# Moving the input-row, head-row and last-pad loads from the sync queue to the scalar queue, paced by the evictions

A Trainium2 kernel in raw Bass, reviewed for correctness before it was run.

## The reference

~~~python
import numpy as np
import jax
import jax.numpy as jnp
def _softmax(x, axis=-1):
    return jax.nn.softmax(x, axis=axis)
def _gelu(x):
    return jax.nn.gelu(x, approximate=True)
def _silu(x):
    return jax.nn.silu(x)
def _sigmoid(x):
    return jax.nn.sigmoid(x)
def _layernorm(x, axis=-1, eps=1e-5):
    m = jnp.mean(x, axis=axis, keepdims=True)
    v = jnp.var(x, axis=axis, keepdims=True)
    return (x - m) / jnp.sqrt(v + eps)
def _scatter_add(tgt, idx, src, axis=0):
    return tgt.at[idx].add(src)
def _segment_sum(src, seg, n):
    return jax.ops.segment_sum(src, seg, n)
kernel_name = 'mk_conv_preact_d2_conv_nchw8_71512b'
def setup_inputs(seed: int = 0):
    np.random.seed(seed)
    _w = jnp.asarray
    def _rec_inputs():
        import jax
        import jax.numpy as jnp
        _gk = jax.random.key(seed)
        x = -9.629e-05 + 1 * jax.random.normal(jax.random.fold_in(_gk, 1), (8, 8, 1024, 1024), jnp.float32)
        return x
    x = _rec_inputs()
    def _L0_conv_setup():
        import jax, jax.numpy as jnp
        import numpy as np
        import math
        B, C_IN, C_OUT = (32, 8, 8)
        H, W = (1024, 1024)
        KH, KW = (3, 3)
        STRIDE = 1
        PAD = 1
        key = jax.random.key(seed)
        k1, k2, k3 = jax.random.split(key, 3)
        stdv = math.sqrt(1.0 / (C_IN * KH * KW))
        x = jax.random.normal(k1, (B, C_IN, H, W), dtype=jnp.float32)
        weight = jax.random.uniform(k2, (C_OUT, C_IN, KH, KW), dtype=jnp.float32, minval=-stdv, maxval=stdv)
        bias = jax.random.uniform(k3, (C_OUT,), dtype=jnp.float32, minval=-stdv, maxval=stdv)
        return {'input': x, 'weight': weight, 'bias': bias}
    _L0_conv_all = _L0_conv_setup()
    _L0_conv_in = {k: v for k, v in _L0_conv_all.items() if k in ('weight', 'bias', )}
    del _L0_conv_all
    def _L1_conv_setup():
        import jax, jax.numpy as jnp
        import numpy as np
        key = jax.random.key(seed)
        k1, k2, k3 = jax.random.split(key, 3)
        x = jax.random.normal(k1, (16, 8, 1024, 1024), dtype=jnp.float32)
        weight = jax.random.normal(k2, (8, 8, 3, 3), dtype=jnp.float32) * 0.1
        bias = jax.random.normal(k3, (8,), dtype=jnp.float32) * 0.1
        return {'x': x, 'weight': weight, 'bias': bias}
    _L1_conv_all = _L1_conv_setup()
    _L1_conv_in = {k: v for k, v in _L1_conv_all.items() if k in ('weight', 'bias', )}
    del _L1_conv_all
    return {
        "x": x,
        "L0_conv_weight": _L0_conv_in["weight"],
        "L0_conv_bias": _L0_conv_in["bias"],
        "L1_conv_weight": _L1_conv_in["weight"],
        "L1_conv_bias": _L1_conv_in["bias"],
    }
def reference(x, L0_conv_weight, L0_conv_bias, L1_conv_weight, L1_conv_bias):
    import jax
    import jax.numpy as jnp
    def _L0_conv_ref(input, weight, bias):
        import jax, jax.numpy as jnp
        import numpy as np
        import math
        B, C_IN, C_OUT = (32, 8, 8)
        H, W = (1024, 1024)
        KH, KW = (3, 3)
        STRIDE = 1
        PAD = 1
        out = jax.lax.conv_general_dilated(input, weight, window_strides=(STRIDE, STRIDE), padding=[(PAD, PAD), (PAD, PAD)], dimension_numbers=('NCHW', 'OIHW', 'NCHW'))
        return out + bias[None, :, None, None]
    def _L1_conv_ref(x, weight, bias):
        import jax, jax.numpy as jnp
        import numpy as np
        out = jax.lax.conv_general_dilated(x, weight, window_strides=(1, 1), padding=((1, 1), (1, 1)), dimension_numbers=('NCHW', 'OIHW', 'NCHW'))
        return out + bias[None, :, None, None]
    def _gn(v, G=4, eps=1e-5):
        B_, C_, H_, W_ = v.shape
        g = v.reshape(B_, G, C_ // G, H_, W_)
        m = jnp.mean(g, axis=(2, 3, 4), keepdims=True)
        s = jnp.var(g, axis=(2, 3, 4), keepdims=True)
        return ((g - m) / jnp.sqrt(s + eps)).reshape(v.shape)
    def _ln_c(v, eps=1e-6):
        m = jnp.mean(v, axis=1, keepdims=True)
        s = jnp.var(v, axis=1, keepdims=True)
        return (v - m) / jnp.sqrt(s + eps)
    def _ln_t(v, eps=1e-5):
        m = jnp.mean(v, axis=-1, keepdims=True)
        s = jnp.var(v, axis=-1, keepdims=True)
        return (v - m) / jnp.sqrt(s + eps)
    def _to_tokens(v):
        B_, C_, H_, W_ = v.shape
        return v.reshape(B_, C_, H_ * W_).transpose(0, 2, 1)
    def _from_tokens(t, like):
        B_, C_, H_, W_ = like.shape
        return t.transpose(0, 2, 1).reshape(B_, C_, H_, W_)
    x = x + _L0_conv_ref(_gn(x), L0_conv_weight, L0_conv_bias)
    x = x + _L1_conv_ref(_gn(x), L1_conv_weight, L1_conv_bias)
    return x
_drawn_inputs = setup_inputs
def setup_inputs(seed=0):
    import zlib
    import numpy as np
    out = dict(_drawn_inputs(seed))
    spreads = {}
    factors = {}
    for name, (base, spread) in spreads.items():
        noise = np.random.default_rng([zlib.crc32(name.encode()), seed]).standard_normal(out[name].shape)
        drawn = base * np.exp(spread * noise) if base else spread * noise
        out[name] = jnp.asarray(drawn.astype(out[name].dtype))
    for name, factor in factors.items():
        out[name] = (out[name] * factor).astype(out[name].dtype)
    return out
~~~

## The kernel before

This version passed the check below.

~~~python
from contextlib import ExitStack
import concourse.bass as bass
from concourse import mybir
F32 = mybir.dt.float32
ALU = mybir.AluOpType
ACT = mybir.ActivationFunctionType
AX_X = mybir.AxisListType.X
P = 128
CH = 8
IMAGES = 8
SIDE = 1024
GROUPS = 4
GROUP_CH = CH // GROUPS
GROUP_SIZE = GROUP_CH * SIDE * SIDE
EPS = 1e-5
BANK = 512
KW = 3
ROWS = P // CH
HALF = P // 2
TILE = P // 4
BLOCKS = SIDE // ROWS
UNITS = BLOCKS // 2
TRIP = 4
TRIPS = UNITS // TRIP
SLOTS = 2 * TRIP
LAST_SLOT = SLOTS - 1
PASSES = 2 * IMAGES
WHOLE, SPLIT = range(2)
HALVES = SIDE // BANK
RING = 4
EVICTS = 3
FREE = 6
STAT_ROWS = 256
STATS = CH * SIDE // STAT_ROWS
STAT_SLOTS = 4
STAT_PARTS = STAT_ROWS * SIDE // P // BANK
PER_GROUP = STATS * STAT_PARTS // GROUPS
MID_PARTS = UNITS * 2 * HALVES
STAT_UNITS = sorted(list(range(0, 60, 2)) + [31, 33])
STAT_AHEAD = 2
assert len(STAT_UNITS) == STATS
MEETS_WHOLE = ((2, 0, 0, 2), (3, 0, 1, 1), (4, 0, 2, 0), (5, 1, 3, 0), (6, 2, 3, 0), (7, 3, 3, 0))
MEETS_MAIN = ((0, 0, 2, 0), (1, 1, 3, 0), (2, 2, 3, 0), (3, 3, 3, 0))
MEETS_ABOVE = ((2, 0, 0, 2), (3, 0, 1, 1))
BANDS = 2 * 2 * (len(MEETS_WHOLE) + len(MEETS_MAIN) + len(MEETS_ABOVE))
def stat_at(g):
    return [i for i in range(STATS) if STAT_UNITS[i] == g]
def conv_preact_blocks(nc: bass.Bass, x: bass.AP, taps: bass.AP, bias_in: bass.AP,
                       group_sums: bass.AP, out: bass.AP):
    mid = nc.dram_tensor("mid_dram", (IMAGES, SIDE * CH, SIDE), F32).ap()
    x_rows = x.rearrange("n c h w -> (n c h) w")
    x_by_row = x.rearrange("n c h w -> h n c w")
    out_by_row = out.rearrange("n c h w -> h n c w")
    with ExitStack() as ctx:
        def sb(name, shape, dt=F32):
            return ctx.enter_context(nc.sbuf_tensor(name, shape, dt))
        def sem(name):
            return ctx.enter_context(nc.semaphore(name))
        x_tile = sb("x_tile", [P, SLOTS, SIDE + 2])
        out_tile = sb("out_tile", [P, RING, 2, SIDE])
        stat_tile = sb("stat_tile", [P, STAT_SLOTS, STAT_PARTS * BANK])
        head = sb("head", [P, SIDE])
        pad_row = sb("pad_row", [P, SIDE])
        zeros = sb("zeros", [P, SIDE])
        one = sb("one", [P, TILE])
        ones = sb("ones", [P, SLOTS, 2])
        band = sb("band", [P, 2, 2, KW, TILE])
        ident = sb("ident", [P, 2, TILE])
        is_first = sb("is_first", [P, 1])
        is_above = sb("is_above", [P, 1])
        same_group = sb("same_group", [P, P])
        bias_col = sb("bias_col", [P, 2])
        own_group = sb("own_group", [P, GROUPS])
        mid_group = sb("mid_group", [P, GROUPS])
        average = sb("average", [P, P])
        wts = sb("wts", [P, 2, KW, TILE])
        plain = sb("plain", [P, KW, TILE])
        bias = sb("bias", [P, 1])
        bn_x = sb("bn_x", [P, STATS * STAT_PARTS, 6])
        bn_mid = sb("bn_mid", [P, MID_PARTS, 6])
        mv_x = sb("mv_x", [P, GROUPS, 2])
        mv_mid = sb("mv_mid", [P, 2])
        share = sb("share", [P, GROUPS])
        mean = sb("mean", [P, GROUPS])
        shift = sb("shift", [P, GROUPS])
        var = sb("var", [P, GROUPS])
        root = sb("root", [P, GROUPS])
        rstd = sb("rstd", [P, GROUPS])
        newton = sb("newton", [P, GROUPS])
        picked = sb("picked", [P, 2, GROUPS])
        own_mean = sb("own_mean", [P, 1])
        own_rstd = sb("own_rstd", [P, 1])
        taken = sb("taken", [P, 1])
        above = sb("above", [P, 1])
        conv = ctx.enter_context(nc.psum_tensor("conv", [P, 2, 2, SIDE], F32))
        setup_loaded = sem("setup_loaded")
        SETUP = 16 * (BANDS + 2)
        bands_zeroed = sem("bands_zeroed")
        constants = sem("constants")
        CONSTANTS = 1 + 6 + 2 + 2
        rows_loaded = [sem(f"rows_loaded{s}") for s in range(SLOTS)]
        head_loaded, last_pad_loaded = sem("head_loaded"), sem("last_pad_loaded")
        stored = [sem(f"stored{s}") for s in range(RING)]
        stat_loaded = [sem(f"stat_loaded{s}") for s in range(STAT_SLOTS)]
        stat_used = sem("stat_used")
        unit_begun, results_seen = sem("unit_begun"), sem("results_seen")
        sums_begun, rows_wanted = sem("sums_begun"), sem("rows_wanted")
        half_added, conv_done = sem("half_added"), sem("conv_done")
        evicted, mid_taken = sem("evicted"), sem("mid_taken")
        mean_share, mean_summed = sem("mean_share"), sem("mean_summed")
        var_share, var_summed, var_read = sem("var_share"), sem("var_summed"), sem("var_read")
        root_done = sem("root_done")
        mean_known, pad_row_filled = sem("mean_known"), sem("pad_row_filled")
        taken_known, bias_summed = sem("taken_known"), sem("bias_summed")
        pads_written, wts_ready = sem("pads_written"), sem("wts_ready")
        chain = sem("chain")
        def units_through(n, g):
            return 2 * UNITS * n + (g + 1)
        def blocks_through(n, g):
            return 16 * (2 * TRIPS * n + (g // TRIP + 1))
        def stores_before(n, g):
            return 32 * (2 * UNITS // RING * n + g // RING)
        def evicts_through(n, g, parts):
            return EVICTS * 2 * UNITS * n + (EVICTS * g + parts + FREE)
        block = ctx.enter_context(nc.Block())
        @block.sync
        def _(sp):
            def load_stat(n, i, used):
                s = i % STAT_SLOTS
                if used is not None:
                    sp.wait_ge(stat_used, used)
                    sp.sem_inc(rows_wanted)
                sp.dma_start(stat_tile[:, s],
                             x_rows[bass.ds((n * STATS + i) * STAT_ROWS, STAT_ROWS), :]
                             .rearrange("(p a) w -> p (a w)", p=P)).then_inc(stat_loaded[s], 16)
            def rows_of(layer, n, first, rows):
                if layer == 0:
                    return x_by_row[first:first + rows, bass.ds(n, 1)].rearrange("r n c w -> r (n c) w")
                return mid[bass.ds(n, 1), CH * first:CH * (first + rows), :] \
                    .rearrange("n a w -> (n a) w")
            def load_block(layer, n, b):
                first = ROWS * b + 1
                rows = ROWS - 1 if b == BLOCKS - 1 else ROWS
                sp.dma_start(x_tile[0:CH * rows, b % SLOTS, 1:SIDE + 1],
                             rows_of(layer, n, first, rows)).then_inc(rows_loaded[b % SLOTS], 16)
            def load_head(layer, n):
                sp.dma_start(head[P - CH:P, :], rows_of(layer, n, 0, 1)).then_inc(head_loaded, 16)
            def load_last_pad(layer, n):
                sp.wait_ge(pad_row_filled, 2 * n + (layer + 1))
                sp.sem_inc(rows_wanted)
                sp.dma_start(x_tile[P - CH:P, LAST_SLOT, 1:SIDE + 1], pad_row[0:CH, :]) \
                    .then_inc(last_pad_loaded, 16)
            def image(n, last_image):
                for g in range(2 * UNITS):
                    layer, u = divmod(g, UNITS)
                    if not last_image:
                        for i in stat_at(g):
                            load_stat(n + 1, i, STATS * n + (STATS + i + 1 - STAT_SLOTS))
                    sp.wait_ge(conv_done, units_through(n, g))
                    sp.sem_inc(rows_wanted)
                    if g == UNITS:
                        for s in range(RING):
                            sp.wait_ge(stored[s], stores_before(n, UNITS + s))
                            sp.sem_inc(rows_wanted)
                    if g == UNITS - TRIP:
                        for s in range(RING):
                            sp.wait_ge(stored[s], stores_before(n, UNITS - TRIP - RING + s))
                            sp.sem_inc(rows_wanted)
                    if u == 0:
                        if layer == 0:
                            sp.wait_ge(stored[0], stores_before(n, RING))
                            sp.sem_inc(rows_wanted)
                            load_head(1, n)
                        elif not last_image:
                            load_head(0, n + 1)
                    def load(to, of):
                        at = g + to
                        if at // UNITS < 2:
                            load_block(at // UNITS, n, 2 * (at % UNITS) + of)
                        elif not last_image:
                            load_block(0, n + 1, 2 * (at % UNITS) + of)
                    if (g + TRIP - 1) % UNITS == UNITS - 1:
                        load_last_pad(layer, n)
                        load(TRIP, 0)
                        sp.wait_ge(last_pad_loaded, 32 * n + 16 * (layer + 1))
                        sp.sem_inc(rows_wanted)
                        load(TRIP - 1, 1)
                    else:
                        load(TRIP - 1, 1)
                        load(TRIP, 0)
            for i in range(STAT_SLOTS):
                load_stat(0, i, None)
            for i in range(STAT_SLOTS, STATS):
                load_stat(0, i, i + 1 - STAT_SLOTS)
                if i == STATS - STAT_SLOTS:
                    load_head(0, 0)
                    for b in range(LAST_SLOT):
                        load_block(0, 0, b)
            with sp.Fori(0, IMAGES - 1) as n:
                image(n, False)
            image(IMAGES - 1, True)
            for s in range(RING):
                sp.wait_ge(stored[s], stores_before(IMAGES - 1, 2 * UNITS + s))
                sp.sem_inc(rows_wanted)
        @block.gpsimd
        def _(pool):
            pool.memset(ident[:, :, :], 0.0)
            pool.memset(is_first[:, :], 0.0)
            pool.memset(is_above[:, :], 0.0)
            pool.memset(average[:, :], 1.0 / P)
            pool.memset(one[:, :], 1.0).then_inc(constants, 1)
            made = [1]
            def alone(instruction):
                made[0] += 1
                instruction.then_inc(constants, 1)
                pool.wait_ge(constants, made[0])
            pool.wait_ge(constants, 1)
            for h in range(2):
                part = slice(HALF * h, HALF * (h + 1))
                alone(pool.affine_select(ident[part, WHOLE], one[part, :], [[-1, TILE]],
                                         ALU.is_equal, 0.0, -3 * CH, 1))
                for q, moved in ((2 * h, CH), (2 * h + 1, -3 * CH)):
                    part = slice(TILE * q, TILE * (q + 1))
                    alone(pool.affine_select(ident[part, SPLIT], one[part, :], [[-1, TILE]],
                                             ALU.is_equal, 0.0, moved, 1))
            part = slice(P - TILE, P)
            alone(pool.affine_select(is_first[part, :], one[part, 0:1], [[0, 1]],
                                     ALU.is_ge, 0.0, -3 * CH, 1))
            alone(pool.affine_select(is_above[part, :], one[part, 0:1], [[0, 1]],
                                     ALU.is_ge, 0.0, 3 * CH - 1, -1))
            pool.wait_ge(setup_loaded, SETUP)
            alone(pool.tensor_scalar(own_group[:, :], same_group[:, 0:CH:GROUP_CH],
                                     float(ROWS * GROUP_CH), 0.0, ALU.mult, ALU.add))
            alone(pool.tensor_scalar(mid_group[:, :], same_group[:, 0:CH:GROUP_CH],
                                     float(ROWS * GROUP_CH * GROUPS), 0.0, ALU.mult, ALU.add))
            def store(n, g, i):
                layer, u = divmod(g, UNITS)
                row = ROWS * (2 * u + i)
                if layer == 0:
                    to = mid[bass.ds(n, 1), CH * row:CH * (row + ROWS), :].rearrange("n a w -> (n a) w")
                else:
                    to = out_by_row[row:row + ROWS, bass.ds(n, 1)].rearrange("r n c w -> r (n c) w")
                pool.wait_ge(evicted, evicts_through(n, g, EVICTS if i else 1))
                pool.sem_inc(results_seen)
                pool.dma_start(to, out_tile[:, g % RING, i]).then_inc(stored[g % RING], 16)
            with pool.Fori(0, IMAGES) as n:
                for g in range(2 * UNITS):
                    if g % UNITS == 0:
                        pool.wait_ge(mean_known, 2 * n + (g // UNITS + 1))
                        pool.sem_inc(results_seen)
                        pool.tensor_scalar(pad_row[0:CH, :], zeros[0:CH, :], own_mean[0:CH, 0:1],
                                           None, ALU.add).then_inc(pad_row_filled, 1)
                    for i in range(2):
                        store(n, g, i)
        @block.scalar
        def _(act):
            act.dma_start(bias_col[:, :], bias_in).then_inc(setup_loaded, 16)
            act.dma_start(same_group[:, :], group_sums[:, 0, :]).then_inc(setup_loaded, 16)
            act.sem_inc(evicted, FREE)
            act.wait_ge(bands_zeroed, 1)
            def load_taps(layer, kind, start, met):
                r, lo, hi, tap = met
                act.dma_start(band[start + CH * r:start + CH * (r + 1), layer, kind, :,
                                   CH * lo:CH * (hi + 1)],
                              taps[layer, :, :, CH * tap:CH * (tap + hi - lo + 1)]) \
                   .then_inc(setup_loaded, 16)
            for layer in range(2):
                for h in range(2):
                    for met in MEETS_WHOLE:
                        load_taps(layer, WHOLE, HALF * h, met)
                    for met in MEETS_MAIN:
                        load_taps(layer, SPLIT, HALF * h, met)
                    for met in MEETS_ABOVE:
                        load_taps(layer, SPLIT, HALF * h + TILE, met)
            def evict(n, g, first_image):
                layer, u = divmod(g, UNITS)
                slot, parity = g % RING, g % 2
                act.wait_ge(conv_done, units_through(n, g))
                if g >= RING or not first_image:
                    act.wait_ge(stored[slot], stores_before(n, g))
                if layer == 0 and u >= RING:
                    act.wait_ge(mid_taken, UNITS * n + (u - RING + 1))
                if layer == 1 and u < RING:
                    act.wait_ge(mid_taken, UNITS * n + (UNITS + u - RING + 1))
                act.activation(out_tile[:, slot, 0], conv[:, parity, 0], ACT.Identity,
                               bias=bias[:, 0:1]).then_inc(evicted, 1)
                act.activation(out_tile[HALF:P, slot, 1], conv[0:HALF, parity, 1], ACT.Identity,
                               bias=bias[0:HALF, 0:1]).then_inc(evicted, 1)
                act.activation(out_tile[0:HALF, slot, 1], conv[HALF:P, parity, 1], ACT.Identity,
                               bias=bias[HALF:P, 0:1]).then_inc(evicted, 1)
            def image(n, first_image):
                for layer in range(2):
                    act.wait_ge(var_read, 2 * n + (layer + 1))
                    act.activation(root[:, :], var[:, :], ACT.Sqrt).then_inc(root_done, 1)
                    act.wait_ge(wts_ready, 2 * n + (layer + 1))
                    for u in range(UNITS):
                        evict(n, layer * UNITS + u, first_image)
            image(0, True)
            with act.Fori(1, IMAGES) as n:
                image(n, False)
        @block.tensor
        def _(pe):
            def sums(p):
                pe.wait_ge(evicted, EVICTS * UNITS * p + (FREE - EVICTS))
                pe.wait_ge(mean_share, p + 1)
                pe.sem_inc(unit_begun)
                nc.tensor.matmul(conv[:, 0, 0, 0:GROUPS], average[:, :], share[:, :], start=True,
                                 stop=True).then_inc(mean_summed, 1)
                pe.wait_ge(var_share, p + 1)
                pe.sem_inc(unit_begun)
                nc.tensor.matmul(conv[:, 0, 0, 0:GROUPS], average[:, :], share[:, :], start=True,
                                 stop=True).then_inc(var_summed, 1)
                pe.wait_ge(taken_known, p + 1)
                pe.sem_inc(unit_begun)
                for j in range(P // TILE):
                    for kw in range(KW):
                        last = nc.tensor.matmul(
                            conv[TILE * j:TILE * (j + 1), 0, 0, GROUPS:GROUPS + 1],
                            plain[0:HALF, kw], taken[0:HALF, :],
                            start=(kw == 0), stop=(kw == KW - 1))
                last.then_inc(bias_summed, 1)
            def rows_of(first, rows, slot, c, kw):
                at = c * BANK + kw
                return x_tile[first:first + rows, slot, at:at + BANK]
            def columns_of(parity, i, quarter, c):
                column = TILE * ((quarter + 2 * i) % 4)
                return conv[column:column + TILE, parity, i, c * BANK:(c + 1) * BANK]
            def whole(parity, j, c, kw):
                for i in range(2):
                    for h in range(2):
                        part = slice(HALF * h, HALF * (h + 1))
                        nc.tensor.matmul(columns_of(parity, i, 2 * h + 1, c), wts[part, WHOLE, kw],
                                         rows_of(HALF * h, HALF, 2 * j + i, c, kw),
                                         start=(kw == 0), stop=(kw == KW - 1))
            def split(parity, j, c, kw):
                first, end = c == 0 and kw == 0, c == 1 and kw == KW - 1
                for i in range(2):
                    slot = 2 * j + i
                    for h in range(2):
                        part = slice(HALF * h, HALF * h + TILE)
                        nc.tensor.matmul(columns_of(parity, i, 2 * h, c), wts[part, SPLIT, kw],
                                         rows_of(HALF * h, TILE, slot, c, kw), start=first, stop=end)
                        q = 1 if h else 3
                        part = slice(TILE * q, TILE * (q + 1))
                        above = slot if h else (slot - 1) % SLOTS
                        last = nc.tensor.matmul(columns_of(parity, i, 2 * h, 1 - c),
                                                wts[part, SPLIT, kw],
                                                rows_of(TILE * q, TILE, above, 1 - c, kw),
                                                start=first, stop=end)
                return last
            def convolve(p, t, j):
                parity = j % 2
                for i in range(2):
                    pe.wait_ge(rows_loaded[2 * j + i], 16 * (TRIPS * p + t) + 16)
                pe.wait_ge(evicted, EVICTS * (UNITS * p + TRIP * t) + (EVICTS * (j - 1) + FREE))
                pe.sem_inc(unit_begun)
                whole(parity, j, 0, 0)
                split(parity, j, 0, 0)
                whole(parity, j, 0, 1)
                split(parity, j, 0, 1)
                whole(parity, j, 0, 2)
                split(parity, j, 0, 2).then_inc(half_added, 1)
                whole(parity, j, 1, 0)
                pe.wait_ge(half_added, UNITS * p + TRIP * t + (j + 1))
                pe.sem_inc(unit_begun)
                split(parity, j, 1, 0)
                whole(parity, j, 1, 1)
                split(parity, j, 1, 1)
                whole(parity, j, 1, 2)
                last = split(parity, j, 1, 2)
                last.then_inc(conv_done, 1)
            pe.wait_ge(setup_loaded, SETUP)
            pe.wait_ge(constants, CONSTANTS)
            with pe.Fori(0, PASSES) as p:
                sums(p)
                pe.wait_ge(pads_written, p + 1)
                pe.wait_ge(wts_ready, p + 1)
                pe.sem_inc(unit_begun)
                with pe.Fori(0, TRIPS) as t:
                    for j in range(TRIP):
                        convolve(p, t, j)
        @block.vector
        def _(dve):
            AT_START, FOR_IMAGE = 1, 26
            begun, steps = [0], [0]
            def after_all(instruction):
                steps[0] += 1
                return instruction.then_inc(chain, 1)
            def wait_for_all():
                dve.wait_ge(chain, begun[0] + steps[0])
            def take_x(n, i, turn):
                s = i % STAT_SLOTS
                dve.wait_ge(stat_loaded[s], 16 * (n * (STATS // STAT_SLOTS) + turn))
                for q in range(STAT_PARTS):
                    last = dve.bn_stats(bn_x[:, i * STAT_PARTS + q, :],
                                        stat_tile[:, s, q * BANK:(q + 1) * BANK])
                last.then_inc(stat_used, 1)
            def take_mid(n, u):
                for i in range(2):
                    dve.wait_ge(evicted, evicts_through(n, u, EVICTS if i else 1))
                    for h in range(HALVES):
                        last = dve.bn_stats(bn_mid[:, (2 * u + i) * HALVES + h, :],
                                            out_tile[:, u % RING, i, h * BANK:(h + 1) * BANK])
                last.then_inc(mid_taken, 1)
            def mean_shares(layer):
                if layer == 0:
                    for g in range(GROUPS):
                        last = dve.bn_aggr(mv_x[:, g, :],
                                           bn_x[:, g * PER_GROUP:(g + 1) * PER_GROUP, :]
                                           .rearrange("p a b -> p (a b)"))
                    after_all(last)
                    wait_for_all()
                    dve.tensor_copy(share[:, :], mv_x[:, :, 0]).then_inc(mean_share, 1)
                else:
                    after_all(dve.bn_aggr(mv_mid[:, :], bn_mid[:, :, :].rearrange("p a b -> p (a b)")))
                    wait_for_all()
                    dve.tensor_scalar(share[:, :], mid_group[:, :], mv_mid[:, 0:1], None, ALU.mult) \
                       .then_inc(mean_share, 1)
            def var_shares(p, layer):
                dve.wait_ge(mean_summed, p + 1)
                after_all(dve.tensor_copy(mean[:, :], conv[:, 0, 0, 0:GROUPS]))
                wait_for_all()
                if layer == 0:
                    after_all(dve.tensor_tensor(shift[:, :], mv_x[:, :, 0], mean[:, :], ALU.subtract))
                else:
                    after_all(dve.tensor_scalar(shift[:, :], mean[:, :], mv_mid[:, 0:1], None,
                                                ALU.subtract))
                wait_for_all()
                after_all(dve.tensor_tensor(shift[:, :], shift[:, :], shift[:, :], ALU.mult))
                wait_for_all()
                if layer == 0:
                    dve.tensor_tensor(share[:, :], shift[:, :], mv_x[:, :, 1], ALU.add) \
                       .then_inc(var_share, 1)
                else:
                    dve.scalar_tensor_tensor(share[:, :], shift[:, :], mv_mid[:, 1:2],
                                             mid_group[:, :], ALU.add, ALU.mult) \
                       .then_inc(var_share, 1)
            def variance(p):
                dve.wait_ge(var_summed, p + 1)
                dve.tensor_scalar(var[:, :], conv[:, 0, 0, 0:GROUPS], EPS, None, ALU.add) \
                   .then_inc(var_read, 1)
            def make_weights(p, layer):
                dve.tensor_tensor(picked[:, 0], own_group[:, :], mean[:, :], ALU.mult)
                dve.wait_ge(root_done, p + 1)
                after_all(dve.reciprocal(rstd[:, :], root[:, :]))
                wait_for_all()
                dve.tensor_reduce(own_mean[:, :], picked[:, 0], AX_X, ALU.add).then_inc(mean_known, 1)
                after_all(dve.tensor_tensor(newton[:, :], rstd[:, :], rstd[:, :], ALU.mult))
                wait_for_all()
                after_all(dve.tensor_tensor(newton[:, :], newton[:, :], var[:, :], ALU.mult))
                wait_for_all()
                dve.tensor_scalar(taken[:, :], own_mean[:, :], -1.0, None, ALU.mult)
                after_all(dve.tensor_scalar(newton[:, :], newton[:, :], -0.5, 1.5, ALU.mult, ALU.add))
                wait_for_all()
                after_all(dve.tensor_tensor(rstd[:, :], rstd[:, :], newton[:, :], ALU.mult))
                wait_for_all()
                after_all(dve.tensor_tensor(picked[:, 1], own_group[:, :], rstd[:, :], ALU.mult))
                wait_for_all()
                after_all(dve.tensor_reduce(own_rstd[:, :], picked[:, 1], AX_X, ALU.add))
                wait_for_all()
                dve.tensor_scalar(plain[:, :, :], band[:, layer, WHOLE], own_rstd[:, 0:1], None,
                                  ALU.mult).then_inc(taken_known, 1)
                after_all(dve.tensor_scalar(wts[:, :, :, :], band[:, layer], own_rstd[:, 0:1], None,
                                            ALU.mult))
                wait_for_all()
                dve.tensor_tensor(wts[:, :, 1], wts[:, :, 1], ident[:, :], ALU.add)
            def write_pads(p):
                part = slice(P - TILE, P)
                dve.tensor_tensor(above[:, :], own_mean[:, :], is_above[:, :], ALU.mult)
                dve.tensor_scalar(x_tile[:, :, 0:SIDE + 2:SIDE + 1], ones[:, :, :],
                                  own_mean[:, 0:1], None, ALU.mult)
                after_all(dve.engine_nop())
                wait_for_all()
                dve.wait_ge(head_loaded, 16 * (p + 1))
                dve.tensor_scalar(x_tile[part, LAST_SLOT, 1:SIDE + 1], head[part, :],
                                  is_first[part, 0:1], above[part, 0:1], ALU.mult, ALU.add) \
                   .then_inc(pads_written, 1)
            def make_bias(p, layer):
                dve.wait_ge(bias_summed, p + 1)
                dve.tensor_scalar(bias[:, :], conv[:, 0, 0, GROUPS:GROUPS + 1],
                                  bias_col[:, layer:layer + 1], None, ALU.add).then_inc(wts_ready, 1)
            def sums_of(n, layer):
                p = 2 * n + layer
                mean_shares(layer)
                var_shares(p, layer)
                variance(p)
                make_weights(p, layer)
                write_pads(p)
                make_bias(p, layer)
            def image(n, last_image):
                begun[0] = FOR_IMAGE * n + AT_START
                steps[0] = 0
                dve.wait_ge(stat_used, STATS * n + STATS)
                dve.sem_inc(sums_begun)
                sums_of(n, 0)
                for g in range(2 * UNITS):
                    if g == UNITS:
                        dve.wait_ge(mid_taken, UNITS * n + UNITS)
                        dve.sem_inc(sums_begun)
                        sums_of(n, 1)
                    if g < UNITS:
                        take_mid(n, g)
                    if not last_image:
                        for i in stat_at(g - STAT_AHEAD):
                            take_x(n + 1, i, i // STAT_SLOTS + 1)
                assert steps[0] == FOR_IMAGE, steps
            after_all(dve.memset(band[:, :, :, :, :], 0.0))
            wait_for_all()
            dve.engine_nop().then_inc(bands_zeroed, 1)
            dve.memset(head[:, :], 0.0)
            dve.memset(zeros[:, :], 0.0)
            dve.memset(ones[:, :, :], 1.0)
            with dve.Fori(0, STATS // STAT_SLOTS) as k:
                for s in range(STAT_SLOTS):
                    dve.wait_ge(stat_loaded[s], 16 * (k + 1))
                    for q in range(STAT_PARTS):
                        last = dve.bn_stats(
                            bn_x[:, bass.ds(k * (STAT_SLOTS * STAT_PARTS) + (s * STAT_PARTS + q), 1), :]
                            .rearrange("p a b -> p (a b)"),
                            stat_tile[:, s, q * BANK:(q + 1) * BANK])
                    last.then_inc(stat_used, 1)
            dve.wait_ge(setup_loaded, SETUP)
            dve.wait_ge(constants, CONSTANTS)
            with dve.Fori(0, IMAGES - 1) as n:
                image(n, False)
            image(IMAGES - 1, True)
def _taps(weight, np):
    return np.transpose(np.asarray(weight)[:, :, ::-1, :], (1, 3, 2, 0)).reshape(CH, KW, -1)
def _group_sums(np):
    channel, row = np.arange(P) % CH, np.arange(P) // CH
    same = (channel[:, None] // GROUP_CH) == (channel[None, :] // GROUP_CH)
    inner = (row >= 1) & (row <= ROWS - 2)
    parts = (same / (ROWS * GROUP_CH), same * inner[:, None] / GROUP_SIZE,
             same * (row == 0)[:, None] / GROUP_SIZE,
             same * (row == ROWS - 1)[:, None] / GROUP_SIZE)
    return np.ascontiguousarray(np.stack(parts, axis=1), dtype=np.float32)
def kernel(x, L0_conv_weight, L0_conv_bias, L1_conv_weight, L1_conv_bias):
    import numpy as np
    import concourse.bacc as bacc
    from concourse.bass_utils import run_bass_kernel_spmd
    biases = np.stack([np.asarray(L0_conv_bias), np.asarray(L1_conv_bias)], axis=1)
    arrays = {
        "x_dram": np.ascontiguousarray(x),
        "taps_dram": np.ascontiguousarray(np.stack([_taps(L0_conv_weight, np),
                                                    _taps(L1_conv_weight, np)])),
        "bias_dram": np.ascontiguousarray(np.tile(biases, (ROWS, 1))),
        "group_sums_dram": _group_sums(np),
    }
    nc = bacc.Bacc("TRN2", target_bir_lowering=False, num_devices=1)
    args = [nc.dram_tensor(name, a.shape, mybir.dt.from_np(a.dtype), kind="ExternalInput").ap()
            for name, a in arrays.items()]
    out = nc.dram_tensor("out_dram", (IMAGES, CH, SIDE, SIDE), F32, kind="ExternalOutput").ap()
    conv_preact_blocks(nc, *args, out)
    result = run_bass_kernel_spmd(nc, [arrays], core_ids=[0])
    return result.results[0]["out_dram"]
~~~

## The change

The loads of convolution input blocks, the head row and the bottom pad row move from the sync engine's queue to the scalar engine's queue. Each is issued right after the eviction whose `conv_done` wait already shows that the `x_tile` slots are free. The sync queue keeps only the statistics loads, those for the next image paced by `conv_done` and `stat_used`, so neither stream holds up the other. The first head row and the first seven blocks are requested at start-up, directly after the tap loads, instead of behind the statistics pass.

~~~diff
--- before.py
+++ after.py
@@ -103,9 +103,10 @@
         stored = [sem(f"stored{s}") for s in range(RING)]
         stat_loaded = [sem(f"stat_loaded{s}") for s in range(STAT_SLOTS)]
         stat_used = sem("stat_used")
         unit_begun, results_seen = sem("unit_begun"), sem("results_seen")
-        sums_begun, rows_wanted = sem("sums_begun"), sem("rows_wanted")
+        sums_begun = sem("sums_begun")
+        rows_wanted, rows_asked = sem("rows_wanted"), sem("rows_asked")
         half_added, conv_done = sem("half_added"), sem("conv_done")
         evicted, mid_taken = sem("evicted"), sem("mid_taken")
         mean_share, mean_summed = sem("mean_share"), sem("mean_summed")
         var_share, var_summed, var_read = sem("var_share"), sem("var_summed"), sem("var_read")
@@ -132,77 +133,22 @@
                     sp.sem_inc(rows_wanted)
                 sp.dma_start(stat_tile[:, s],
                              x_rows[bass.ds((n * STATS + i) * STAT_ROWS, STAT_ROWS), :]
                              .rearrange("(p a) w -> p (a w)", p=P)).then_inc(stat_loaded[s], 16)
-            def rows_of(layer, n, first, rows):
-                if layer == 0:
-                    return x_by_row[first:first + rows, bass.ds(n, 1)].rearrange("r n c w -> r (n c) w")
-                return mid[bass.ds(n, 1), CH * first:CH * (first + rows), :] \
-                    .rearrange("n a w -> (n a) w")
-            def load_block(layer, n, b):
-                first = ROWS * b + 1
-                rows = ROWS - 1 if b == BLOCKS - 1 else ROWS
-                sp.dma_start(x_tile[0:CH * rows, b % SLOTS, 1:SIDE + 1],
-                             rows_of(layer, n, first, rows)).then_inc(rows_loaded[b % SLOTS], 16)
-            def load_head(layer, n):
-                sp.dma_start(head[P - CH:P, :], rows_of(layer, n, 0, 1)).then_inc(head_loaded, 16)
-            def load_last_pad(layer, n):
-                sp.wait_ge(pad_row_filled, 2 * n + (layer + 1))
-                sp.sem_inc(rows_wanted)
-                sp.dma_start(x_tile[P - CH:P, LAST_SLOT, 1:SIDE + 1], pad_row[0:CH, :]) \
-                    .then_inc(last_pad_loaded, 16)
-            def image(n, last_image):
-                for g in range(2 * UNITS):
-                    layer, u = divmod(g, UNITS)
-                    if not last_image:
-                        for i in stat_at(g):
-                            load_stat(n + 1, i, STATS * n + (STATS + i + 1 - STAT_SLOTS))
-                    sp.wait_ge(conv_done, units_through(n, g))
+            def image(n):
+                for i in range(STATS):
+                    sp.wait_ge(conv_done, units_through(n, STAT_UNITS[i] - 1) if STAT_UNITS[i] else
+                               2 * UNITS * n + 1)
                     sp.sem_inc(rows_wanted)
-                    if g == UNITS:
-                        for s in range(RING):
-                            sp.wait_ge(stored[s], stores_before(n, UNITS + s))
-                            sp.sem_inc(rows_wanted)
-                    if g == UNITS - TRIP:
-                        for s in range(RING):
-                            sp.wait_ge(stored[s], stores_before(n, UNITS - TRIP - RING + s))
-                            sp.sem_inc(rows_wanted)
-                    if u == 0:
-                        if layer == 0:
-                            sp.wait_ge(stored[0], stores_before(n, RING))
-                            sp.sem_inc(rows_wanted)
-                            load_head(1, n)
-                        elif not last_image:
-                            load_head(0, n + 1)
-                    def load(to, of):
-                        at = g + to
-                        if at // UNITS < 2:
-                            load_block(at // UNITS, n, 2 * (at % UNITS) + of)
-                        elif not last_image:
-                            load_block(0, n + 1, 2 * (at % UNITS) + of)
-                    if (g + TRIP - 1) % UNITS == UNITS - 1:
-                        load_last_pad(layer, n)
-                        load(TRIP, 0)
-                        sp.wait_ge(last_pad_loaded, 32 * n + 16 * (layer + 1))
-                        sp.sem_inc(rows_wanted)
-                        load(TRIP - 1, 1)
-                    else:
-                        load(TRIP - 1, 1)
-                        load(TRIP, 0)
+                    load_stat(n + 1, i, STATS * n + (STATS + i + 1 - STAT_SLOTS))
             for i in range(STAT_SLOTS):
                 load_stat(0, i, None)
             for i in range(STAT_SLOTS, STATS):
                 load_stat(0, i, i + 1 - STAT_SLOTS)
-                if i == STATS - STAT_SLOTS:
-                    load_head(0, 0)
-                    for b in range(LAST_SLOT):
-                        load_block(0, 0, b)
             with sp.Fori(0, IMAGES - 1) as n:
-                image(n, False)
-            image(IMAGES - 1, True)
+                image(n)
             for s in range(RING):
                 sp.wait_ge(stored[s], stores_before(IMAGES - 1, 2 * UNITS + s))
-                sp.sem_inc(rows_wanted)
         @block.gpsimd
         def _(pool):
             pool.memset(ident[:, :, :], 0.0)
             pool.memset(is_first[:, :], 0.0)
@@ -271,9 +217,57 @@
                     for met in MEETS_MAIN:
                         load_taps(layer, SPLIT, HALF * h, met)
                     for met in MEETS_ABOVE:
                         load_taps(layer, SPLIT, HALF * h + TILE, met)
-            def evict(n, g, first_image):
+            def rows_of(layer, n, first, rows):
+                if layer == 0:
+                    return x_by_row[first:first + rows, bass.ds(n, 1)].rearrange("r n c w -> r (n c) w")
+                return mid[bass.ds(n, 1), CH * first:CH * (first + rows), :] \
+                    .rearrange("n a w -> (n a) w")
+            def load_block(layer, n, b):
+                first = ROWS * b + 1
+                rows = ROWS - 1 if b == BLOCKS - 1 else ROWS
+                act.dma_start(x_tile[0:CH * rows, b % SLOTS, 1:SIDE + 1],
+                             rows_of(layer, n, first, rows)).then_inc(rows_loaded[b % SLOTS], 16)
+            def load_head(layer, n):
+                act.dma_start(head[P - CH:P, :], rows_of(layer, n, 0, 1)).then_inc(head_loaded, 16)
+            def load_last_pad(layer, n):
+                act.wait_ge(pad_row_filled, 2 * n + (layer + 1))
+                act.sem_inc(rows_asked)
+                act.dma_start(x_tile[P - CH:P, LAST_SLOT, 1:SIDE + 1], pad_row[0:CH, :]) \
+                    .then_inc(last_pad_loaded, 16)
+            def load_next(n, g, last_image):
+                layer, u = divmod(g, UNITS)
+                if g == UNITS:
+                    for s in range(RING):
+                        act.wait_ge(stored[s], stores_before(n, UNITS + s))
+                        act.sem_inc(rows_asked)
+                if g == UNITS - TRIP:
+                    for s in range(RING):
+                        act.wait_ge(stored[s], stores_before(n, UNITS - TRIP - RING + s))
+                        act.sem_inc(rows_asked)
+                if layer == 1 and u == 0 and not last_image:
+                    load_head(0, n + 1)
+                if layer == 0 and u == RING:
+                    act.wait_ge(stored[0], stores_before(n, RING))
+                    act.sem_inc(rows_asked)
+                    load_head(1, n)
+                def load(to, of):
+                    at = g + to
+                    if at // UNITS < 2:
+                        load_block(at // UNITS, n, 2 * (at % UNITS) + of)
+                    elif not last_image:
+                        load_block(0, n + 1, 2 * (at % UNITS) + of)
+                if (g + TRIP - 1) % UNITS == UNITS - 1:
+                    load_last_pad(layer, n)
+                    load(TRIP, 0)
+                    act.wait_ge(last_pad_loaded, 32 * n + 16 * (layer + 1))
+                    act.sem_inc(rows_asked)
+                    load(TRIP - 1, 1)
+                else:
+                    load(TRIP - 1, 1)
+                    load(TRIP, 0)
+            def evict(n, g, first_image, last_image):
                 layer, u = divmod(g, UNITS)
                 slot, parity = g % RING, g % 2
                 act.wait_ge(conv_done, units_through(n, g))
                 if g >= RING or not first_image:
@@ -287,18 +281,23 @@
                 act.activation(out_tile[HALF:P, slot, 1], conv[0:HALF, parity, 1], ACT.Identity,
                                bias=bias[0:HALF, 0:1]).then_inc(evicted, 1)
                 act.activation(out_tile[0:HALF, slot, 1], conv[HALF:P, parity, 1], ACT.Identity,
                                bias=bias[HALF:P, 0:1]).then_inc(evicted, 1)
-            def image(n, first_image):
+                load_next(n, g, last_image)
+            def image(n, first_image=False, last_image=False):
                 for layer in range(2):
                     act.wait_ge(var_read, 2 * n + (layer + 1))
                     act.activation(root[:, :], var[:, :], ACT.Sqrt).then_inc(root_done, 1)
                     act.wait_ge(wts_ready, 2 * n + (layer + 1))
                     for u in range(UNITS):
-                        evict(n, layer * UNITS + u, first_image)
-            image(0, True)
-            with act.Fori(1, IMAGES) as n:
-                image(n, False)
+                        evict(n, layer * UNITS + u, first_image, last_image)
+            load_head(0, 0)
+            for b in range(LAST_SLOT):
+                load_block(0, 0, b)
+            image(0, first_image=True)
+            with act.Fori(1, IMAGES - 1) as n:
+                image(n)
+            image(IMAGES - 1, last_image=True)
         @block.tensor
         def _(pe):
             def sums(p):
                 pe.wait_ge(evicted, EVICTS * UNITS * p + (FREE - EVICTS))
~~~

## The check

The check is the build for the chip, then a run in the instruction-level simulator with its race detector on. The run must end, and the outputs must be finite and agree with the reference within bounds. The ways it can end:

A. it passes
B. a data race: two accesses to the same memory (SBUF, PSUM or DRAM) that nothing orders, a PSUM bank conflict among them
C. a semaphore race: a wait that different increments can meet, or an increment or clear that is not ordered with a wait and can change what the wait sees
D. deadlock or hang: instructions wait on each other for ever, whether the build finds the cycle, the simulator stops, or the run times out
E. NaN or inf turns up in an output or on the way
F. wrong values: finite, but they differ from the reference by more than the check allows
G. a read of memory that was never written or still holds another tile's data, or an access out of bounds
H. the build refuses the kernel: no space, an operand or instruction that the hardware rules do not allow, or a check of the builder such as low-precision accumulation
I. the chip stops the program with an error

## The review, before the run

**`x_tile` slots in steady state.** `load_next(n, g)` follows `act.wait_ge(conv_done, units_through(n, g))` in the same queue. It refills slots (2g-1)%8 and 2g%8. Unit g was the last reader of both, and slot 2g+1 is left alone for unit g+1. The DMA follows three activations, but it needs only the wait ahead of them and none of their results. This is safe provided the queue issues in order past that wait.

**`rows_loaded` counts.** Each slot gets eight loads of 16 per pass. PE waits for `16 * (TRIPS * p + t) + 16`. Blocks 0 to 6 of the next pass are issued at u = 28 to 31, and block 7 at u = 0. The counts match.

**Reads of `mid`.** At g = 28 ACT waits for `stores_before(n, 24 + s)`, so units 0 to 23 are stored. Loads at g = 28 to 31 reach row 112 at most, which lies in unit 3. At g = 32 it waits for every layer-0 store. `load_head(1, n)` moved to u = 4 and waits for unit 0's store, a value the eviction already required. Safe.

**`pad_row` and the last pad.** `pad_row_filled` reaches 2n+layer+1 at unit 0 of the pass. `last_pad_loaded` is awaited before block 63 is issued, so `rows_loaded[7]` implies the pad has landed. Safe.

**Deadlock.** Unit u needs loads from `load_next(u-3)` and `load_next(u-4)`, and those need only earlier convolutions. At g = 28 and g = 32 Pool can finish the awaited stores without anything further from ACT. Sync's statistics loads wait on `conv_done` of a unit before the one where DVE consumes them (STAT_UNITS+2), and on `stat_used` four slots back. No cycle was found.

**Loop bounds.** ACT runs image 0, then 1 to 6, then 7. Sync runs 0 to 6, loading n+1. Both are right. The final `stored` waits reach 4096, which equals 128 units × 32. The dropped `sem_inc` there has no reader.

**`head` after start-up.** It is rewritten after `conv_done` of a unit in the same pass. That unit ran after `pads_written`, so `write_pads` has already read the old row. Safe.

**`head` at start-up: the least trusted place.** DVE runs:
- `dve.engine_nop().then_inc(bands_zeroed, 1)`
- `dve.memset(head[:, :], 0.0)`

The memset comes after the increment and covers all 128 partitions, including 120 to 127.

ACT now runs `act.wait_ge(bands_zeroed, 1)`, the 48 tap DMAs, and then `load_head(0, 0)`, which writes `head[P - CH:P, :]`. No other wait stands between. `bands_zeroed` covers the band memset only, so nothing orders the head memset before this DMA. The two write the same bytes.

The old code did order them. Sync issued `load_head(0, 0)` at i = 28, after waiting for `stat_used` ≥ 25. DVE raises `stat_used` from `bn_stats` instructions that follow the memset in its own stream. Moving the load to ACT dropped that edge.

No later wait repairs it. `write_pads` waits on `head_loaded`, which shows that the DMA landed but not that it landed after the memset.

In time the memset probably finishes first: 1024 elements at about one per cycle is roughly 1.1 µs, while ACT still has 48 DMAs to issue. The values would then be right. Per the Trainium skill's big-picture page, engines run independent streams ordered only through semaphores, so likely timing is no ordering. A race detector that follows semaphores should report it.

**Start-up block loads.** Slots 0 to 6 are fresh. The loads touch columns 1 to 1024, and `write_pads` touches columns 0 and 1025 of those slots. Disjoint.

**Numerics and shapes.** The access patterns and the arithmetic are unchanged, and a plain load is allowed on ACT as on sync.

Chances: A 6%, B 86%, C 2%, D 2%, E 0.5%, F 1.5%, G 0.5%, H 1%, I 0.5%.

Forecast: B

## The result

The version failed with a data race.

~~~text
RaceCondition: Single-core race (core 0)
WRITE(head) without proper synchronization with prior op WRITE(head) which is DVE instruction #3, but this WRITE is only synchronized with DVE instructions through #2. The current op is SDMA packets on HWDGE queue of Activation (qActDynamicHW) engines 0,1,2,3,4,5,6,7 (#50 on engine 0).
Prior Instruction I-4661 : DVE Memset out=[dt.float32@head_set:[[1024, 128], [1, 1024]]] mode=Const constant=0 
Current Instruction I-1925 : ACT DMACopy out=[dt.float32@head_set+122880:[[1024, 8], [1, 1024]]] in=[dt.float32@x_dram_set:[[1048576, 8], [1, 1024]]] queue=qActDynamicHW mode=Copy oob_is_err=True cce_op=AluOpType.bypass single_packet=False ant_dge_precooked=True  update:S[head_loaded]+=16
~~~

## The repair

A later version passed the same check. Against the failing version:

~~~diff
--- before.py
+++ after.py
@@ -503,10 +503,10 @@
                         for i in stat_at(g - STAT_AHEAD):
                             take_x(n + 1, i, i // STAT_SLOTS + 1)
                 assert steps[0] == FOR_IMAGE, steps
+            dve.memset(head[:, :], 0.0)
             after_all(dve.memset(band[:, :, :, :, :], 0.0))
             wait_for_all()
             dve.engine_nop().then_inc(bands_zeroed, 1)
-            dve.memset(head[:, :], 0.0)
             dve.memset(zeros[:, :], 0.0)
             dve.memset(ones[:, :, :], 1.0)
             with dve.Fori(0, STATS // STAT_SLOTS) as k:
~~~

## Which parts matter

Each of these was run through the same check:

- only the part of the repair at lines 506 to 506 (from `after_all(dve.memset(band[:, :, :, :, :], 0.0))`) of the failing version: failed with a data race, as before
- only the part of the repair at lines 509 to 509 (from `dve.memset(head[:, :], 0.0)`) of the failing version: read memory that it had not written, or went out of bounds ("RuntimeError: Attempt to read data for sbuf tensor head (id: 9) accessed memory that's partially uninitialized")

## Why

**The fault.** In the failing version DVE starts with `after_all(dve.memset(band[:, :, :, :, :], 0.0))`, then `dve.engine_nop().then_inc(bands_zeroed, 1)`, then `dve.memset(head[:, :], 0.0)`. The increment of `bands_zeroed` therefore says nothing about the head memset, which comes after it in DVE's stream.

Ahead of this load ACT waits once for DVE, in `act.wait_ge(bands_zeroed, 1)`. It then issues the 48 tap DMAs and, with no further wait, `load_head(0, 0)`. That DMA writes `head[P - CH:P, :]`, which is partitions 120 to 127. The memset covers all 128 partitions, so both write those eight rows and no semaphore orders them.

**How the message follows.** Not counting the wait, DVE's first three instructions are the band memset, the nop and the head memset. This fits the tool's text: the prior write is "DVE instruction #3", and the DMA is "only synchronized with DVE instructions through #2". The offset 122880 is 120 × 1024, the first of the eight rows. The queue is `qActDynamicHW`, and the instruction carries `update:S[head_loaded]+=16`. A source of eight channels 1048576 elements apart, one row each, is the head row of an image of `x`.

**What the change removed.** Before, sync issued `load_head(0, 0)` at `i == STATS - STAT_SLOTS`, after a wait on `stat_used`. DVE increments `stat_used` after `bn_stats` instructions that stand behind the head memset in its stream. That wait had been ordering memset and DMA, though it was written to free statistics slots. On ACT the load has no such wait.

The later wait in `write_pads`, `dve.wait_ge(head_loaded, 16 * (p + 1))`, orders the DMA before the read. It does not order the DMA after the memset.

**The repair.** It moves one line. `dve.memset(head[:, :], 0.0)` now stands ahead of the band memset, so the nop's increment of `bands_zeroed` comes after it in DVE's stream. The ACT wait that already existed now covers it. The order is real: `wait_for_all()` holds the nop until the band memset, which runs behind the head memset on the same engine, is done. So this is a cure and not a silenced check. The move does not change what `head` is meant to hold.

The runs of the parts show that both halves of the move are needed:
- **Only the added line at 506.** The old memset is still behind the increment and still races with the DMA. The run failed with a data race, as before.
- **Only the removal at 509.** The head memset is gone. The DMA fills partitions 120 to 127, but `write_pads` reads `head[part, :]` with `part = slice(P - TILE, P)`, which is 96 to 127. The run failed on partially uninitialized `head`.

Every line of the repair belongs to this one move. The rest of the change to the queues is left as it was, and the repaired version passed.

**Not settled.** No run shows which of the two writes lands first, or what values the failing version would give. Moving the `bands_zeroed` increment below the head memset instead, or clearing only partitions 96 to 119, might also serve. Both are not run.

## On a chip

Harm is possible but unlikely in time: if the DMA landed first, the memset would zero the copy of row 0 of image 0 in `head`, and the first layer's rows near the top edge would be wrong with no error. By the code, the memset covers 1024 elements per partition, which at the one cycle per element that the Trainium skill's VectorE page gives is roughly 1.1 µs, while ACT still has 48 DMAs to issue, so it probably finishes first; no chip run is shown. That nothing but a semaphore orders two engines rests on the Trainium skill's big-picture page.

## The review in hindsight

The review was right in letter, buffer and cause. The deciding step was reading the order of two lines: "The memset comes after the increment and covers all 128 partitions, including 120 to 127." It then asked what had ordered the pair before, and found the `stat_used` wait: "Moving the load to ACT dropped that edge."

It also refused two tempting ways to close the suspicion. It noted that `head_loaded` "shows that the DMA landed but not that it landed after the memset". It worked out that the memset would probably win in time, and held that "likely timing is no ordering".

The places it called safe (`x_tile` slots, `mid`, the last pad, the loop bounds and the start-up block loads) are consistent with the repaired version passing with all of them unchanged. No real flaw shows in the steps that led to the forecast.

## What to carry to other kernels

When a DMA moves to another engine's queue, list every wait that stood ahead of it in the old queue, those written for some other buffer included, and find what replaces each one for every access of the DMA, the first write of the destination included. A start-up memset counts as a write: check that it stands before the increment the new issuer waits on, not just in the same engine's opening lines, and that it is complete when that increment fires. Before dropping a memset that a load partly overwrites, compare the partitions loaded with the partitions read, as the run without the head memset shows.
